# A change to a kernel

A Trainium2 kernel in raw Bass. Each change is traced through the code before it is run; then its result is given, and at the end why.

## The inputs

The reference program's inputs, by name, type and shape:

~~~text
x: float32 [16, 128, 512]
ctx_1024: float32 [16, 2048, 512]
L0_xattn_wq: float32 [512, 512]
L0_xattn_bq: float32 [512]
L0_xattn_wk: float32 [512, 512]
L0_xattn_bk: float32 [512]
L0_xattn_wv: float32 [512, 512]
L0_xattn_bv: float32 [512]
L0_xattn_wo: float32 [512, 512]
L0_xattn_bo: float32 [512]
L0_attn_in_proj_w: float32 [2048, 512]
L0_attn_conv_w: float32 [1024, 4]
L0_attn_conv_b: float32 [1024]
L0_attn_x_proj_w: float32 [64, 1024]
L0_attn_dt_proj_w: float32 [1024, 32]
L0_attn_dt_proj_b: float32 [1024]
L0_attn_A_log: float32 [1024, 16]
L0_attn_D: float32 [1024]
L0_attn_out_proj_w: float32 [512, 1024]
L0_attn_mlp_w1: float32 [2048, 512]
L0_attn_mlp_b1: float32 [2048]
L0_attn_mlp_w2: float32 [512, 2048]
L0_attn_mlp_b2: float32 [512]
L0_attn_norm1_w: float32 [512]
L0_ffn_cond: float32 [4, 2048, 256]
L0_ffn_mask: float32 [4, 2048]
L0_ffn_W_shared: float32 [512, 512]
L0_ffn_W_expert: float32 [512, 512]
L0_ffn_W_gate: float32 [512, 7]
L0_ffn_bias: float32 [512]
~~~

## The kernel

This version passes the check below. Parts that the changes do not touch are left out, as marked.

~~~python
from contextlib import ExitStack
import numpy as np
import concourse.bass as bass
from concourse import mybir
F32 = mybir.dt.float32
F32R = mybir.dt.float32r
ALU = mybir.AluOpType
ACT = mybir.ActivationFunctionType
AX = mybir.AxisListType
P = 128
LN_EPS = 1e-5
RMS_EPS = 1e-6
class Chain:
    def __init__(self, eng, sem):
        self.eng, self.sem, self.base, self.n = eng, sem, 0, 0
# ... lines 16 to 24 left out
def cross_attention(nc, x, wq_t, bq, ctx_t, wk_t, wv_t, bk, bv, bo, q_dram, attn_dram, x_dram, heads, semaphores):
# ... lines 26 to 47 left out
    with ExitStack() as ctx:
        def sb(name, shape, dt=F32):
            return ctx.enter_context(nc.sbuf_tensor(name, shape, dt))
        def sem(name):
            return semaphores.enter_context(nc.semaphore(name))
# ... lines 53 to 118 left out
        def block_cols(s):
            return slice(s * block_keys, (s + 1) * block_keys)
        def head_rows(j):
            return slice(j * hd, (j + 1) * hd)
# ... lines 123 to 186 left out
        def run_gpsimd(pool):
# ... lines 188 to 195 left out
            def low_part(n, slot):
                pool.wait_ge(c_hi_ready, n + 1)
                pool.tensor_tensor(c_lo[:, slot], c_raw[:], c_hi[:, slot].bitcast(F32),
                                   ALU.subtract).then_inc(c_lo_ready, 1)
# ... lines 200 to 222 left out
        def run_scalar(act):
            act.sem_inc(v_ready, chunks)
            def high_queries(i):
                for b in range(group):
                    act.wait_ge(turned, i * group + b + 1)
                    act.copy(xn_hi[i % 2][:, :, b * P:(b + 1) * P],
# ... lines 229 to 244 left out
            def batch(i):
                for s in range(blocks):
# ... lines 247 to 251 left out
                    for r in range(per_block):
# ... lines 253 to 257 left out
                        act.copy(v_sb[:, s * per_block + r, :], value_bank(s, r)).then_inc(v_ready, 1)
                for t in range(tiles):
# ... lines 260 to 266 left out
                    if t == 0:
                        act.wait_ge(proj_ready, (i + 1) * blocks * 2 * chunks)
                        act.copy(v_sb[:, tiles - 1, :], value_bank(blocks - 1, per_block - 1)).then_inc(v_ready, 1)
            with act.Fori(0, batches) as i:
                batch(i)
        def run_vector(dve):
# ... lines 273 to 277 left out
            def split_weights(n, loaded, hi, lo):
                dve.wait_ge(loaded, 16)
                raw = v_sb[:, n * chunks:(n + 1) * chunks, :]
                dve.tensor_copy(hi[:], raw).then_inc(weights_high, 1)
                dve.wait_ge(weights_high, n + 1)
                dve.tensor_tensor(lo[:], raw, hi[:].bitcast(F32), ALU.subtract).then_inc(weights_split, 1)
# ... lines 284 to 286 left out
            def normalise(i):
# ... lines 288 to 299 left out
                for b in range(group):
                    ins = dve.tensor_scalar(xn[:, b, :], x_sb[i][:, b, :], moments[:, b, 0:1],
                                            rstd[:, b:b + 1], ALU.subtract, ALU.mult)
                ins.then_inc(xn_ready, 1)
            def low_queries(i):
                for b in range(group):
                    cols = slice(b * P, (b + 1) * P)
                    dve.wait_ge(xn_hi_ready, i * group + b + 1)
                    dve.tensor_tensor(xn_lo[i % 2][:, :, cols], turned_ps[:, b, :].rearrange("p (k t) -> p k t", t=P),
                                      xn_hi[i % 2][:, :, cols].bitcast(F32), ALU.subtract).then_inc(xn_lo_ready, 1)
# ... lines 310 to 314 left out
            dve.tensor_tensor(wq_lo, wq, wq_hi.bitcast(F32), ALU.subtract).then_inc(wq_split, 1)
# ... lines 316 to 324 left out
            def split_queries(i):
# ... lines 326 to 328 left out
                dve.tensor_tensor(q_lo[:], q_raw[:], q_hi[:].bitcast(F32), ALU.subtract).then_inc(q_split, 1)
            def low_keys(n, s, g):
                dve.wait_ge(k_hi_ready, n * chunks + g + 1)
                dve.scalar_tensor_tensor(k_lo[:, g, block_cols(s)], proj[:, g % 2, :], bk_sb[:, g:g + 1],
                                         k_hi[:, g, block_cols(s)].bitcast(F32), ALU.add, ALU.subtract
# ... lines 334 to 341 left out
            def divide(i, g):
                n = i * chunks + g
                qs = slice(g * queries, (g + 1) * queries)
# ... lines 345 to 401 left out
        def run_tensor(pe):
# ... lines 403 to 413 left out
            def project_queries(i, g):
                if i * chunks + g >= 2:
                    pe.wait_ge(q_ready, i * chunks + g - 1)
                cols = slice(g * P, (g + 1) * P)
                for n, (w, a) in enumerate(((wq_hi, xn_hi), (wq_lo, xn_hi), (wq_hi, xn_lo))):
# ... lines 419 to 448 left out
            def project_k(i, s, g, first):
# ... lines 450 to 459 left out
                gs = slice(g * P, (g + 1) * P)
# ... lines 461 to 464 left out
            def project_v(i, s, r, part=None):
# ... lines 466 to 474 left out
                rs = slice(r * P, (r + 1) * P)
# ... lines 476 to 495 left out
            def score_tile(i, t):
                ts = slice(t * P, (t + 1) * P)
# ... lines 498 to 508 left out
                for g in range(chunks):
                    for n, (k_part, q_part) in enumerate(((k_hi, q_hi), (k_hi, q_lo), (k_lo, q_hi))):
# ... lines 511 to 582 left out
def mamba(nc, x, attn_dram, wo_t, w_in_t, conv_w, conv_b, w_x_t, w_dt_t, dt_b, a_log, d_skip,
# ... lines 584 to 586 left out
    taps = conv_w.shape[2]
    rank = w_dt_t.shape[0]
    states = a_log.shape[2]
    chunks, inner_chunks = width // P, inner // P
    group = 2
    steps = batches // group
    T = group * seq
    pairs = inner_chunks // 2
    SG = 2
    groups = states // SG
    units = groups * pairs
    rows = rank + 2 * states
    half = inner_chunks // 2
# ... lines 600 to 618 stand in the diff
        def sb(name, shape, dt=F32):
            return ctx.enter_context(nc.sbuf_tensor(name, shape, dt))
        def psum(name, shape):
            return ctx.enter_context(nc.psum_tensor(name, shape, F32))
        def sem(name):
            return semaphores.enter_context(nc.semaphore(name))
        xn = sb("b_xn", [P, 2, group, width])
        conv_w_sb, conv_b_sb = sb("b_conv_w", [P, inner_chunks, taps]), sb("b_conv_b", [P, inner_chunks])
        a_neg, d_sb = sb("b_a", [P, inner_chunks, states]), sb("b_d", [P, inner_chunks])
        ident = sb("b_ident", [P, P])
        zeros = sb("b_zeros", [P, SG * 2 * group])
        stats, moments = sb("b_stats", [P, group, 6]), sb("b_moments", [P, group, 2])
        eps_ln, eps_rms = sb("b_eps_ln", [P, group]), sb("b_eps_rms", [P, group])
# ... lines 632 to 668 left out
        x_product, tap_ready, x_taken = sem("b_x_product"), sem("b_tap_ready"), sem("b_x_taken")
# ... lines 670 to 697 left out
        def x_bank(n):
            return n % 3
        def z_bank(n):
            return 1 if n == 0 else 2
        def on_pool(i):
            return POOL_C_LAST if i == steps - 1 else POOL_C
        def wait_for_c_product(eng, i, m):
            if m in on_pool(i):
                eng.wait_ge(y_part_pool, i * len(POOL_C) + on_pool(i).index(m) + 1)
            else:
                made = [n for n in range(m + 1) if n not in on_pool(i)]
                eng.wait_ge(y_part, i * (units - len(POOL_C)) + len(made))
# ... lines 710 to 716 left out
        def run_sync(sp, store_last, wait_for_scores, load_first):
# ... lines 718 to 721 left out
            for half_k in range(2):
                wait_for_scores(half_k)
                ks = slice(half_k * chunks // 2, (half_k + 1) * chunks // 2)
                sp.dma_start(wo[:, ks], wo_v[:, ks]).then_inc(wo_loaded, 16)
# ... lines 726 to 760 left out
            def body(i, par, first, last):
# ... lines 762 to 773 left out
                else:
                    sp.wait_ge(dt_ready, i * 2 + 1)
                    sp.wait_ge(z_product, steps * pairs)
                    load_first(lambda unit: sp.wait_ge(scanned, i * units + unit + 1),
                               lambda unit: sp.wait_ge(summed, i * units + unit + 1 + 4))
# ... lines 779 to 796 left out
        def run_gpsimd(pool, in_last_step):
# ... lines 798 to 812 left out
            def norm_rstd(j):
# ... lines 814 to 818 left out
                pool.tensor_tensor(shift_ln[:], zeros[:, 0:group], shift_ln[:], ALU.subtract).then_inc(shift_ready, 1)
# ... lines 820 to 825 left out
            def rounding_error(j, h):
                pool.wait_ge(rounded, j * 2 + h + 1)
                pool.tensor_tensor(e_neg[h], e_neg[h], e_round[h], ALU.subtract).then_inc(low_ready, 1)
# ... lines 829 to 838 left out
            def make_dt_u(j, par, p):
                pool.wait_ge(dt_ready, j * 2 + p // 2 + 1)
                pool.wait_ge(u_ready, j + 1)
                pair = slice(2 * p, 2 * p + 2)
# ... lines 843 to 846 left out
            def body(i, par, first, last):
                j = i + 1
                for m in range(units):
# ... lines 850 to 861 left out
                    if m == POOL_DT_U1:
                        make_dt_u(i, par, 1)
                    if m == POOL_DT_H1:
                        make_dt(i, par, 1)
                    if m == POOL_DT_U2:
                        make_dt_u(i, par, 2)
                    if m == POOL_DT_U3:
                        make_dt_u(i, par, 3)
                    if not first and m == POOL_OUT:
                        weigh_out(i - 1)
                    if not last:
                        if m == POOL_RSTD:
                            norm_rstd(j)
                        if m in POOL_LOW:
                            rounding_error(j, POOL_LOW.index(m))
# ... lines 877 to 883 left out
        def run_scalar(act, in_last_step, attention_done):
# ... lines 885 to 904 left out
            def take_turned(j):
                for b in range(group):
                    act.wait_ge(turned, j * group + b + 1)
                    act.copy(xn_t[:, :, b * P:(b + 1) * P],
                             work[:, b, :].rearrange("p (k t) -> p k t", t=P)).then_inc(xn_t_ready, 1)
            def tap(j, par, n):
                act.wait_ge(x_product, j * pairs + n + 1)
                for cc in range(2):
                    c = 2 * n + cc
                    ins = act.activation(u[:, par, c, :], work[:, x_bank(n), cc * T:(cc + 1) * T], ACT.Identity,
                                         bias=conv_b_sb[:, c:c + 1], scale=conv_w_sb[:, c, taps - 1:taps])
                ins.then_inc(tap_ready, 1)
            def silu_u(j, par):
                for h in range(2):
                    act.wait_ge(x_taken, j * pairs + (h + 1) * (pairs // 2))
                    hc = slice(h * half, (h + 1) * half)
                    ins = act.activation(u[:, par, hc, :], u[:, par, hc, :], ACT.Silu)
                ins.then_inc(u_ready, 1)
            def take_z(j, par, n):
                act.wait_ge(z_product, j * pairs + n + 1)
                act.copy(gate[par][:, 2 * n:2 * n + 2, :],
# ... lines 926 to 929 left out
            def take_dbc(j, first):
# ... lines 931 to 933 left out
                act.copy(dt_low[0:rank, :], work[0:rank, 0, 0:T])
                act.copy(bc_rows[rank:rows, :], work[rank:rows, 0, 0:T]).then_inc(dbc_ready, 1)
# ... lines 936 to 955 left out
            def begin_sums(i, par, p):
                act.wait_ge(y_ready, i * pairs + p + 1)
                for cc in range(2):
                    c = 2 * p + cc
                    ins = act.activation(y_ps[:, cc * T:(cc + 1) * T], u[:, par, c, :], ACT.Copy, scale=d_sb[:, c:c + 1])
# ... lines 961 to 980 left out
            def body(i, par, first, last):
                j = i + 1
                for m in range(units):
# ... lines 984 to 997 left out
                    act.copy(slot[:, :, 0], zeros[:])
                    for s in range(SG):
                        for cc in range(2):
                            c, q = 2 * p + cc, (s * 2 + cc) * group
# ... lines 1002 to 1004 left out
                    if m == ACT_LOG1:
# ... lines 1006 to 1008 left out
                    if first:
                        if m in ACT_FIRST_Z:
                            take_z(i, par, 1 + ACT_FIRST_Z.index(m))
                    else:
                        if m == ACT_SQUARES:
                            take_squares(i - 1)
                        if m == ACT_SCALE:
# ... lines 1016 to 1019 left out
                    if m == ACT_XN:
                        layernorm(j, 1 - par)
                    if m == ACT_XN_T:
                        take_turned(j)
                    if m in ACT_TAP:
                        tap(j, 1 - par, ACT_TAP.index(m))
                    if m == ACT_U:
# ... lines 1027 to 1029 left out
                    if m in ACT_ABS:
                        take_t(j, 1 - par, ACT_ABS.index(m))
                    if m in ACT_EXP:
                        exp_of_abs(j, ACT_EXP.index(m))
                    if m in ACT_ROUND:
                        round_sum(j, ACT_ROUND.index(m))
                    if m == ACT_LOG0:
                        log(j, 0)
                    if m in ACT_Z:
                        take_z(j, 1 - par, ACT_Z.index(m))
# ... lines 1040 to 1042 left out
        def run_vector(dve, divide_last):
# ... lines 1044 to 1055 left out
            def convolve(j, par, n):
                dve.wait_ge(tap_ready, j * pairs + n + 1)
                for shift in range(1, taps):
                    for cc in range(2):
                        c = 2 * n + cc
                        out = by_batch(u[:, par, c, :])[:, :, shift:]
                        src = by_batch(work[:, x_bank(n), cc * T:(cc + 1) * T])[:, :, 0:seq - shift]
# ... lines 1063 to 1067 left out
            def rounding_error(j, h):
                dve.wait_ge(rounded, j * 2 + h + 1)
                dve.tensor_tensor(e_neg[h], e_neg[h], e_round[h], ALU.subtract).then_inc(low_ready, 1)
# ... lines 1071 to 1079 left out
            def end_pair(i, par, p):
                dve.wait_ge(summed, i * units + (p + 1) * groups + 4)
                dve.wait_ge(gate_ready, i + 1)
                pair = slice(2 * p, 2 * p + 2)
# ... lines 1084 to 1107 left out
            def body(i, par, first, last):
                j = i + 1
                chain.base, chain.n = (i + 1) * FRONT_LINKS, 0
                for m in range(units):
# ... lines 1112 to 1135 left out
                    if m in DVE_X1:
                        add_heads(j, DVE_X1.index(m), 2)
                    if m in DVE_CONV:
                        convolve(j, 1 - par, DVE_CONV.index(m))
# ... lines 1140 to 1143 left out
        def run_tensor(pe, values_last):
# ... lines 1145 to 1156 left out
                                    stop=(g == chunks - 1))
                ins.then_inc(o_ready, 1)
            def turn(j, par):
                pe.wait_ge(xn_ready, j + 1)
                if j >= 2:
                    pe.wait_ge(sum_ready, (j - 1) * group)
                for b in range(group):
                    for k in range(chunks):
                        ins = pe.transpose(work[:, b, k * P:(k + 1) * P], xn[:, par, b, k * P:(k + 1) * P], ident[:])
                    ins.then_inc(turned, 1)
            def project_in(bank, cc, col):
                for k in range(chunks):
# ... lines 1169 to 1182 stand in the diff
                        pe.wait_ge(x_taken, j * pairs + n + 2)
                    else:
                        pe.wait_ge(z_taken, j * pairs + n)
                ins = project_in(z_bank(n), cc, inner + (2 * n + cc) * P)
                if cc == 1:
                    ins.then_inc(z_product, 1)
            def project_x(j, par):
                pe.wait_ge(u_ready, j + 1)
                for c in range(inner_chunks):
                    ins = pe.matmul(work[0:rows, 0, 0:T], w_x[:, c], u[:, par, c, :],
                                    start=(c == 0), stop=(c == inner_chunks - 1))
                ins.then_inc(dbc_product, 1)
# ... lines 1195 to 1208 left out
                    pe.wait_ge(out_loaded, OUT_LOADED)
                    pe.wait_ge(t_taken, (i + (1 if last else 2)) * 2)
                for b in range(group):
                    for c in (2 * p, 2 * p + 1):
                        ins = pe.matmul(work[:, b, :], gate[par][:, c, b * P:(b + 1) * P], w_out[:, c, :],
                                        start=(c == 0), stop=(c == inner_chunks - 1))
                    if p == pairs - 1:
                        ins.then_inc(out_ready, 1)
            def front(j, par):
                for b in range(group):
                    project_heads(j, b, True)
                values_last()
# ... lines 1221 to 1227 stand in the diff
                pe.wait_ge(loaded, LOADED)
                project_x(j, par)
                for h in range(2):
                    project_dt(j, h)
                for n in range(1, pairs):
                    for cc in range(2):
                        project_in_z(j, n, cc)
            def body(i, par, first, last):
                j = i + 1
                for m in range(units):
                    p, g = m // groups, m % groups
                    if g == 0:
                        pe.wait_ge(y_begun, i * pairs + p + 1)
                    wait_for_c_product(pe, i, m)
                    for s in range(SG):
                        ins = pe.matmul(y_ps[:], ident[:], drive[:, m % 4, s].rearrange("p c t -> p (c t)"),
                                        start=False, stop=(g == groups - 1 and s == SG - 1), skip_group_check=True)
                    ins.then_inc(summed, 1)
                    if not first and m == PE_OUT_LAST:
                        project_out(i - 1, 1 - par, pairs - 1, False)
                    if not last:
                        if m in PE_HEADS:
# ... lines 1250 to 1257 stand in the diff
                            project_dt(j, PE_DT.index(m))
                        if m in PE_IN_Z:
                            project_in_z(j, PE_IN_Z.index(m) // 2, PE_IN_Z.index(m) % 2)
                    if m in PE_OUT:
                        project_out(i, par, PE_OUT.index(m), last)
            run_steps(pe, front, body, lambda: None)
            def sum_added(eng):
                eng.wait_ge(sum_ready, steps * group)
            return lambda: project_out(steps - 1, 1, pairs - 1, True), sum_added
        return run_sync, run_gpsimd, run_scalar, run_vector, run_tensor
def feed_forward(nc, x1_dram, zm_dram, w1_t, b1, w2_t, b2, norm_w, w_gate, w_shared_t, w_expert_t, bias, out, semaphores):
    batches, _, width = x1_dram.shape
    hidden = w2_t.shape[0]
    gates = w_gate.shape[1]
    chunks, hidden_chunks = width // P, hidden // P
    group = 2
    steps = batches // group
    T = group * P
    LOWEST = -3.4e38
    LAG = 3
    GATES_READY = 3
    piece = 2
    pieces = hidden_chunks // piece
# ... lines 1281 to 1286 stand in the diff
        def sb(name, shape, dt=F32):
            return ctx.enter_context(nc.sbuf_tensor(name, shape, dt))
        def psum(name, shape):
            return ctx.enter_context(nc.psum_tensor(name, shape, F32))
        def sem(name):
            return semaphores.enter_context(nc.semaphore(name))
        mix = sb("c_mix", [P, group, width])
        b2_sb, norm_sb, bias_sb = sb("c_b2", [P, width]), sb("c_norm", [P, width]), sb("c_bias", [P, width])
        w_g, w_g_parts = sb("c_w_g", [P, chunks, gates]), sb("c_w_g_parts", [P, chunks, 2, 8], F32R)
        mean_sq = sb("c_mean_sq", [P, group])
        rms_rstd, rstd = sb("c_rms_rstd", [P, group]), sb("c_rstd", [P, group])
        stats, moments = sb("c_stats", [P, group, 6]), sb("c_moments", [P, group, 2])
        top = sb("c_top", [P, group, 8])
# ... lines 1300 to 1303 left out
        with nc.sbuf_tensor("c_w1_raw", [P, chunks, hidden], F32) as w1_raw:
# ... lines 1305 to 1309 left out
        logits, b1_sb = sb("c_logits", [P, group, 8]), sb("c_b1", [P, hidden_chunks])
        zm = sb("c_zm", [P, 2, group, width])
        zm_hi, zm_lo = sb("c_zm_hi", [P, chunks, T], F32R), sb("c_zm_lo", [P, chunks, T], F32R)
        w2_hi = sb("c_w2_hi", [P, hidden_chunks, width], F32R)
        with nc.sbuf_tensor("c_w2_raw", [P, hidden_chunks, width], F32) as w2_raw:
            pass
        w2_lo = sb("c_w2_lo", [P, hidden_chunks, width], F32R)
        w_s_hi = sb("c_w_s_hi", [P, chunks, width], F32R)
        with nc.sbuf_tensor("c_w_s_raw", [P, chunks, width], F32) as w_s_raw:
            pass
        w_s_lo = sb("c_w_s_lo", [P, chunks, width], F32R)
        w_e_hi = sb("c_w_e_hi", [P, chunks, width], F32R)
        with nc.sbuf_tensor("c_w_e_raw", [P, chunks, width], F32) as w_e_raw:
            pass
        w_e_lo = sb("c_w_e_lo", [P, chunks, width], F32R)
        with nc.sbuf_tensor("c_squares", [P, width], F32) as squares_raw:
# ... lines 1326 to 1328 left out
        with nc.sbuf_tensor("c_h", [P, 4, T], F32) as h:
            pass
        h_lo = sb("c_h_lo", [P, 4, T], F32R)
        xf = sb("c_xf", [P, group, width])
        out_sb = x1 = xf
        squares = squares_raw[:]
        acc = psum("c_acc", [P, group, 512])
        experts_ps = psum("c_experts_ps", [P, 2, 512])
        turned_ps = psum("c_turned_ps", [P, group, 512])
        ring = psum("c_ring", [P, 2, 512])
        ready = sem("c_ready")
        zm_loaded, x1_loaded = sem("c_zm_loaded"), sem("c_x1_loaded")
        w1_loaded = (sem("c_w1_even_loaded"), sem("c_w1_odd_loaded"))
        w2_loaded = (sem("c_w2_even_loaded"), sem("c_w2_odd_loaded"))
        consts_loaded, experts_loaded = sem("c_consts_loaded"), sem("c_experts_loaded")
        b1_loaded, w1_high = sem("c_b1_loaded"), sem("c_w1_high")
        w1_split, w2_high, w2_split = sem("c_w1_split"), sem("c_w2_high"), sem("c_w2_split")
        zm_turned, zm_hi_ready, zm_lo_ready = sem("c_zm_turned"), sem("c_zm_hi_ready"), sem("c_zm_lo_ready")
        h_product, h_ready = sem("c_h_product"), sem("c_h_ready")
        h_hi_ready, h_lo_ready = sem("c_h_hi_ready"), sem("c_h_lo_ready")
        h_used = sem("c_h_used")
        zm_biased = sem("c_zm_biased")
        mix_ready, squared, rms_ready = sem("c_mix_ready"), sem("c_squared"), sem("c_rms")
        x2_ready = sem("c_x2_ready")
        moments_ready, rstd_ready, xf_ready = sem("c_moments_ready"), sem("c_rstd_ready"), sem("c_xf_ready")
        xf_turned, xf_hi_ready, xf_lo_ready = sem("c_xf_turned"), sem("c_xf_hi_ready"), sem("c_xf_lo_ready")
        experts_high, experts_split = sem("c_experts_high"), sem("c_experts_split")
        gate_ready, gate_taken, w_g_split = sem("c_gate_ready"), sem("c_gate_taken"), sem("c_w_g_split")
        logits_ready, exp_ready = sem("c_logits_ready"), sem("c_exp_ready")
        ffn_ready, ffn_taken = sem("c_ffn_ready"), sem("c_ffn_taken")
        out_stored = sem("c_out_stored")
        dve_order = sem("c_dve_order")
        x1_v, zm_v, out_v = (t.rearrange("(s b) t d -> s t b d", b=group) for t in (x1_dram, zm_dram, out))
# ... lines 1362 to 1370 left out
        def piece_cols(n):
            return slice(n * piece * P, (n + 1) * piece * P)
        def piece_rows(n):
            return slice(n * piece, (n + 1) * piece)
        def load_w2(sp, n):
            sp.dma_start(w2_raw[:, piece_rows(n), :], w2_v[:, piece_rows(n), :]).then_inc(w2_loaded[n % 2], 16)
        def load_first(sp, wait_for_scan, wait_for_sum):
            for n in range(pieces):
# ... lines 1379 to 1387 left out
        def high_w1(act, m):
            if m in ACT_HIGH:
                n = ACT_HIGH.index(m)
                act.wait_ge(w1_loaded[n % 2], (n // 2 + 1) * 16)
                act.copy(w1_hi[:, :, piece_cols(n)], w1_raw[:, :, piece_cols(n)]).then_inc(w1_high, 1)
        def low_w1(pool, n):
            cols = piece_cols(n)
            pool.wait_ge(w1_high, n + 1)
            pool.tensor_tensor(w1_lo[:, :, cols], w1_raw[:, :, cols], w1_hi[:, :, cols].bitcast(F32),
                               ALU.subtract).then_inc(w1_split, 1)
        def first_low_w1(pool, m):
            if m in POOL_LOW:
                low_w1(pool, POOL_LOW.index(m))
        def run_sync(sp, store_last_zm):
# ... lines 1402 to 1404 left out
            for n in range(2, pieces):
# ... lines 1406 to 1411 left out
            sp.dma_start(w_s_raw[:], w_shared_t.rearrange("(k p) o -> p k o", p=P)).then_inc(experts_loaded, 16)
            sp.dma_start(x1[:], x1_v[0]).then_inc(x1_loaded, 16)
            for dst, src in ((w_g[:], w_gate.rearrange("(k p) o -> p k o", p=P)),
                             (w_e_raw[:], w_expert_t.rearrange("(k p) o -> p k o", p=P))):
                sp.dma_start(dst, src).then_inc(experts_loaded, 16)
# ... lines 1417 to 1430 left out
            sp.wait_ge(out_stored, 16 * (steps + group))
        CONSTS_LOADED, EXPERTS_LOADED = 3 * 16, 3 * 16
        def run_gpsimd(pool, weigh_last):
            pool.memset(ident[:], 0.0).then_inc(ready, 1)
            pool.memset(eps_ln[:], LN_EPS).then_inc(ready, 1)
            pool.memset(eps_rms[:], RMS_EPS).then_inc(ready, 1)
            pool.memset(minus_half[:], -0.5).then_inc(ready, 1)
            pool.memset(logits[:], LOWEST).then_inc(ready, 1)
            pool.wait_ge(ready, 5)
            pool.affine_select(out=ident[:], in_=ident[:], compare_op=ALU.not_equal, fill=1.0, base=0,
                               pattern=[[-1, P]], channel_multiplier=1).then_inc(ready, 1)
            for n in range(len(POOL_LOW), pieces):
                low_w1(pool, n)
            def low_w2(n):
                rows = piece_rows(n)
                pool.wait_ge(w2_high, n + 1)
                pool.tensor_tensor(w2_lo[:, rows, :], w2_raw[:, rows, :], w2_hi[:, rows, :].bitcast(F32),
                                   ALU.subtract).then_inc(w2_split, 1)
            low_w2(0)
            low_w2(1)
# ... lines 1451 to 1456 stand in the diff
                        ks = slice(2 * n, 2 * n + 2)
                        pool.wait_ge(experts_high, 2 * e + n + 1)
                        pool.tensor_tensor(lo[:, ks, :], raw[:, ks, :], hi[:, ks, :].bitcast(F32),
                                           ALU.subtract).then_inc(experts_split, 1)
            def make_rstd(n, out, variance, eps, done, at=slice(0, group)):
                pool.tensor_tensor(out[:, at], variance, eps[:, at], ALU.add).then_inc(done, 1)
                pool.wait_ge(done, n * 2 + 1)
                pool.tensor_tensor(out[:, at], out[:, at], minus_half[:, at], ALU.pow).then_inc(done, 1)
            def tail(t):
                ones = [slice(b, b + 1) for b in range(group)]
                for b in range(group):
                    pool.wait_ge(squared, t * group + b + 1)
                    make_rstd(t + b, rms_rstd, mean_sq[:, ones[b]], eps_rms, rms_ready, ones[b])
                for b in range(group):
                    pool.wait_ge(moments_ready, t + b + 1)
                    make_rstd(t + b, rstd, moments[:, ones[b], 1], eps_ln, rstd_ready, ones[b])
            def body(t, par, first, last):
                pool.wait_ge(consts_loaded, CONSTS_LOADED)
                pool.wait_ge(zm_turned, (t + 1) * group)
# ... lines 1476 to 1482 stand in the diff
                pool.wait_ge(squared, (t + 1) * group)
                make_rstd(t, rms_rstd, mean_sq[:], eps_rms, rms_ready)
                pool.wait_ge(moments_ready, t + 1)
                make_rstd(t, rstd, moments[:, :, 1], eps_ln, rstd_ready)
            run_steps(pool, body)
        def run_scalar(act, take_last_squares, scale_last):
            act.sem_inc(h_ready, 2)
            def take_zm(i):
                for b in range(group):
                    act.wait_ge(zm_turned, i * group + b + 1)
                    act.copy(zm_hi[:, :, b * P:(b + 1) * P],
                             turned_ps[:, b, :].rearrange("p (k t) -> p k t", t=P)).then_inc(zm_hi_ready, 1)
            def take_squares(t):
                for b in range(group):
                    act.wait_ge(mix_ready, t * group + b + 1 + group)
                    act.activation(squares, mix[:, b, :], ACT.Square, scale=float(width) ** -0.5,
                                   accum_out=mean_sq[:, b:b + 1]).then_inc(squared, 1)
                    act.wait_ge(squared, t * group + b + 1)
            def take_xf(t):
                for b in range(group):
                    act.wait_ge(xf_turned, t * group + b + 1)
                    cols, turned = slice(b * P, (b + 1) * P), turned_ps[:, b, :].rearrange("p (k t) -> p k t", t=P)
                    act.copy(xf_hi[:, :, cols], turned).then_inc(xf_hi_ready, 1)
            def exponentials(t):
                act.wait_ge(logits_ready, t + 1)
                for b in range(group):
# ... lines 1509 to 1514 stand in the diff
            def body(i, par, first, last):
                for m in range(hidden_chunks):
                    act.wait_ge(h_product, i * hidden_chunks + m + 1)
                    act.wait_ge(h_used, i * hidden_chunks + m + 1)
# ... lines 1519 to 1526 stand in the diff
                    if m == ACT_XF:
                        take_xf(i - 1)
                    if m == ACT_EXP:
                        exponentials(i - 1)
                if not last:
                    take_zm(i + 1)
            def tail(t):
                take_squares(t)
                take_xf(t)
                for b in range(group):
                    act.wait_ge(logits_ready, t + b + 1)
                    act.activation(exps[:, b, :], top[:, b, :], ACT.Exp, bias=neg_top[:, b:b + 1],
                                   accum_out=exp_sum[:, b:b + 1]).then_inc(exp_ready, 1)
            run_steps(act, body)
            tail(steps - 1)
        def run_vector(dve, add_last_input):
            chain = Chain(dve, dve_order)
            dve.sem_inc(h_lo_ready, 4)
            dve.sem_inc(mix_ready, group)
            dve.sem_inc(ffn_taken, 1)
            dve.wait_ge(ready, 6)
            TAIL_LINKS = group + 11
# ... lines 1549 to 1566 stand in the diff
                    dve.wait_ge(zm_hi_ready, i * group + b + 1)
                    dve.tensor_tensor(zm_lo[:, :, cols], turned_ps[:, b, :].rearrange("p (k t) -> p k t", t=P),
                                      zm_hi[:, :, cols].bitcast(F32), ALU.subtract).then_inc(zm_lo_ready, 1)
            def split_h(i, m):
                n = i * hidden_chunks + m
                dve.wait_ge(h_ready, n + 1 + 2)
                dve.wait_ge(h_used, n + 1)
                dve.tensor_copy(h_hi[:, m % 4, :], h[:, m % 4, :]).then_inc(h_hi_ready, 1)
                dve.wait_ge(h_hi_ready, n + 1)
                dve.tensor_tensor(h_lo[:, m % 4, :], h[:, m % 4, :], h_hi[:, m % 4, :].bitcast(F32),
                                  ALU.subtract).then_inc(h_lo_ready, 1)
            def add_mlp(t, par):
                dve.wait_ge(h_used, (t + 1) * hidden_chunks + 4)
# ... lines 1580 to 1599 left out
            def make_xf(t):
                dve.wait_ge(rstd_ready, t * 2 + 2)
                dve.wait_ge(out_stored, t * 16 + 16)
                for b in range(group):
                    ins = dve.tensor_scalar(xf[:, b, :], mix[:, b, :], moments[:, b, 0:1], rstd[:, b:b + 1],
                                            ALU.subtract, ALU.mult)
# ... lines 1606 to 1609 left out
            def split_xf(t, b):
                cols = slice(b * P, (b + 1) * P)
                dve.wait_ge(xf_hi_ready, t * group + b + 1)
                dve.tensor_tensor(xf_lo[:, :, cols], turned_ps[:, b, :].rearrange("p (k t) -> p k t", t=P),
                                  xf_hi[:, :, cols].bitcast(F32), ALU.subtract).then_inc(xf_lo_ready, 1)
            def take_gate(t):
                dve.wait_ge(gate_ready, t + 1)
                parts = turned_ps[:, 0, 0:group * 16].rearrange("p (b n e) -> p b n e", n=2, e=8)
                chain(dve.tensor_copy(logits[:, :, 0:gates], parts[:, :, 0, 0:gates]))
                dve.tensor_tensor(logits[:, :, 0:gates], logits[:, :, 0:gates], parts[:, :, 1, 0:gates], ALU.add
# ... lines 1620 to 1627 left out
                dve.wait_ge(exp_ready, t + 1)
                chain(dve.reciprocal(exp_sum[:], exp_sum[:]))
                chain(dve.tensor_tensor(two[:], exps[:, :, 0:2], exp_sum[:].unsqueeze(2).to_broadcast([P, group, 2]),
                                        ALU.mult))
                chain(dve.tensor_reduce(two_sum[:], two[:], AX.X, ALU.add))
                chain(dve.reciprocal(two_sum[:], two_sum[:]))
                chain(dve.tensor_tensor(two[:], two[:], two_sum[:].unsqueeze(2).to_broadcast([P, group, 2]), ALU.mult))
                chain(dve.tensor_reduce(token_weight[:], two[:], AX.X, ALU.add))
            def finish(t, b):
                dve.wait_ge(ffn_ready, t * group + b + 1)
                chain(dve.scalar_tensor_tensor(out_sb[:, b, :], experts_ps[:, 1, :], token_weight[:, b:b + 1],
                                               mix[:, b, :], ALU.mult, ALU.add))
# ... lines 1640 to 1659 stand in the diff
                        dve.wait_ge(consts_loaded, CONSTS_LOADED)
                    if m == DVE_X2:
                        make_x2(i - 1)
                    if m == DVE_XF:
                        make_xf(i - 1)
                    if m == DVE_LOW:
                        for b in range(group):
                            split_xf(i - 1, b)
                    if m == DVE_GATE:
                        take_gate(i - 1)
                    if m == DVE_WEIGHTS:
                        weigh(i - 1)
                    if m in DVE_OUT:
                        finish(i - 1, DVE_OUT.index(m))
# ... lines 1674 to 1676 left out
            def tail(t, par):
                ones = [slice(b, b + 1) for b in range(group)]
                def add(b):
                    dve.wait_ge(h_used, (t + 1) * hidden_chunks + 4 - (2 if b == 0 else 0))
# ... lines 1681 to 1694 left out
                def normalise(b):
                    dve.wait_ge(rstd_ready, (t + b) * 2 + 2)
                    dve.wait_ge(out_stored, t * 16 + 16)
                    dve.tensor_scalar(xf[:, b, :], mix[:, b, :], moments[:, b, 0:1], rstd[:, b:b + 1],
                                      ALU.subtract, ALU.mult).then_inc(xf_ready, 1)
# ... lines 1700 to 1702 left out
                def choose(b):
                    dve.wait_ge(gate_ready, t + b + 1)
                    parts = turned_ps[:, b, 0:16].rearrange("p (n e) -> p n e", e=8)
                    chain(dve.tensor_copy(logits[:, b, 0:gates], parts[:, 0, 0:gates]))
                    dve.tensor_tensor(logits[:, b, 0:gates], logits[:, b, 0:gates], parts[:, 1, 0:gates], ALU.add
# ... lines 1708 to 1747 left out
        def run_tensor(pe, project_last_out, sum_added):
# ... lines 1749 to 1759 left out
            def first_product(i, m, first):
                if m == 0:
                    pe.wait_ge(zm_lo_ready, (i + 1) * group)
                if first and m % piece == 0:
                    pe.wait_ge(w1_split, m // piece + 1)
                pe.wait_ge(h_ready, i * hidden_chunks + m + 1)
                cols = slice(m * P, (m + 1) * P)
                for n, (w, z) in enumerate(((w1_hi, zm_hi), (w1_lo, zm_hi), (w1_hi, zm_lo))):
# ... lines 1768 to 1771 left out
            def second_product(i, m, first):
# ... lines 1773 to 1776 left out
                if first and m % piece == 0:
                    pe.wait_ge(w2_split, m // piece + 1)
                pe.wait_ge(h_lo_ready, i * hidden_chunks + m + 1 + 4)
                for b in range(group):
                    rows = slice(b * P, (b + 1) * P)
                    for n, (a, w) in enumerate(((h_hi, w2_hi), (h_lo, w2_hi), (h_hi, w2_lo))):
                        ins = pe.matmul(acc[:, b, :], a[:, m % 4, rows], w[:, m, :], start=(m == 0 and n == 0),
                                        stop=(m == hidden_chunks - 1 and n == 2))
# ... lines 1785 to 1791 left out
            def gate(t):
                pe.wait_ge(w_g_split, GATES_READY)
                pe.wait_ge(xf_lo_ready, (t + 1) * group)
                for b in range(group):
                    cols, at = slice(b * P, (b + 1) * P), b * 16
                    for k in range(chunks):
                        pe.matmul(turned_ps[:, 0, at:at + 16], xf_hi[:, k, cols],
                                  w_g_parts[:, k].rearrange("p n e -> p (n e)"), start=(k == 0), stop=False)
                    for k in range(chunks):
                        ins = pe.matmul(turned_ps[:, 0, at:at + 8], xf_lo[:, k, cols], w_g_parts[:, k, 0, :],
                                        start=False, stop=(k == chunks - 1))
                ins.then_inc(gate_ready, 1)
            def shared(t, b):
                pe.wait_ge(ffn_taken, t * group + b + 1)
                pe.wait_ge(experts_split, 4)
                cols = slice(b * P, (b + 1) * P)
                for n, (a, w) in enumerate(((xf_hi, w_s_hi), (xf_hi, w_s_lo), (xf_lo, w_s_hi))):
# ... lines 1809 to 1811 left out
            def expert(t, b):
                cols = slice(b * P, (b + 1) * P)
                for n, (a, w) in enumerate(((xf_hi, w_e_hi), (xf_hi, w_e_lo), (xf_lo, w_e_hi))):
# ... lines 1815 to 1820 left out
            def body(i, par, first, last):
                for m in range(hidden_chunks):
# ... lines 1823 to 1827 left out
                    if m == PE_TURN:
# ... lines 1829 to 1831 left out
                    if m in PE_SHARED:
                        shared(i - 1, PE_SHARED.index(m))
                    if m in PE_EXPERT:
                        expert(i - 1, PE_EXPERT.index(m))
# ... lines 1836 to 1838 left out
                for m in range(hidden_chunks - LAG, hidden_chunks):
                    second_product(i, m, first)
            def tail(t):
                def last_products(b):
                    for m in range(hidden_chunks - LAG, hidden_chunks):
                        pe.wait_ge(h_lo_ready, t * hidden_chunks + m + 1 + 4)
                        for n, (a, w) in enumerate(((h_hi, w2_hi), (h_lo, w2_hi), (h_hi, w2_lo))):
                            ins = pe.matmul(acc[:, b, :], a[:, m % 4, b * P:(b + 1) * P], w[:, m, :], start=False,
                                            stop=(m == hidden_chunks - 1 and n == 2))
# ... lines 1848 to 1853 left out
                def gate_one(b):
                    cols = slice(b * P, (b + 1) * P)
                    pe.wait_ge(xf_lo_ready, t * group + b + 1)
                    for k in range(chunks):
                        pe.matmul(turned_ps[:, b, 0:16], xf_hi[:, k, cols],
                                  w_g_parts[:, k].rearrange("p n e -> p (n e)"), start=(k == 0), stop=False)
                    for k in range(chunks):
                        ins = pe.matmul(turned_ps[:, b, 0:8], xf_lo[:, k, cols], w_g_parts[:, k, 0, :],
                                        start=False, stop=(k == chunks - 1))
                    ins.then_inc(gate_ready, 1)
                def products(out, b, steps_of, first, last):
                    for n, (a, w) in enumerate(steps_of):
# ... lines 1866 to 1869 left out
                def expert_high(b):
# ... lines 1871 to 1873 left out
                    products(tail_banks(b)[1], b, ((xf_hi, w_e_hi), (xf_hi, w_e_lo)), True, False)
                def experts_rest(b):
                    shared_ps, expert_ps = tail_banks(b)
                    products(expert_ps, b, ((xf_lo, w_e_hi),), False, True).then_inc(ffn_ready, 1)
                    products(shared_ps, b, ((xf_hi, w_s_hi), (xf_hi, w_s_lo), (xf_lo, w_s_hi)), True, True
# ... lines 1879 to 1968 left out
~~~

## The check

Each version is built for the chip and then run in the instruction-level simulator with its race detector on. The run must end, and the outputs must be finite and agree with the reference within bounds. A version can fail by a data race, a semaphore race, a deadlock, NaN or inf, wrong values, a read of memory that it has not written, or a refusal by the build. The simulator fills memory that was never written with NaN and refuses most reads of bytes that still belong to an earlier tile.

## Change 1, to the kernel above

~~~diff
--- before.py
+++ after.py
@@ -600,19 +600,20 @@
     LAST_PAIR_AT = units - groups
     assert seq == P and inner_chunks == 2 * chunks == 8 and rows == 64 and pairs == 4 and taps == 4
     assert steps % 2 == 0 and rank % 32 == 0
-    PE_HEADS, PE_OUT_LAST, PE_TURN, PE_IN_X, PE_X, PE_DT = (0, 2), 3, 6, (8, 9, 10, 12), 16, (18, 21)
+    PE_HEADS, PE_OUT_LAST, PE_TURN, PE_X, PE_DT = (0, 2), 3, 5, 16, (18, 21)
+    PE_IN_X = (5, 7, 8, 8, 9, 9, 12, 12)
     PE_IN_Z, PE_OUT = (13, 14, 15, 17, 22, 23, 25, 26), (27, 29, 31)
-    POOL_DT_U1, POOL_DT_H1, POOL_DT_U2, POOL_DT_U3, POOL_RSTD, POOL_OUT = 0, 3, 6, 8, 5, 11
+    POOL_DT_U1, POOL_DT_H1, POOL_DT_U2, POOL_DT_U3, POOL_RSTD, POOL_OUT = 0, 3, 6, 8, 7, 11
     POOL_LOW = (26, 31)
     POOL_DT_H0 = 30
-    ACT_LOG1, ACT_SQUARES, ACT_XN, ACT_XN_T, ACT_SCALE, ACT_TAP, ACT_U = 1, 8, 7, 9, 13, (11, 12, 14, 16), 17
+    ACT_LOG1, ACT_SQUARES, ACT_XN, ACT_XN_T, ACT_SCALE, ACT_TAP, ACT_U = 1, 8, 6, 7, 13, (11, 12, 14, 16), 17
     ACT_Z, ACT_DBC, ACT_ABS, ACT_EXP = (18, 20, 26, 29), 19, (22, 25), (23, 28)
     ACT_ROUND, ACT_LOG0, ACT_GATE = (24, 30), 27, 4
     ACT_FIRST_Z = (0, 1, 2)
     DVE_SUM, DVE_X1, DVE_CONV = 5, (2, 4), (11, 12, 13, 15)
     Y_BEGIN = (2, 10, 18, 26)
     LATE_GROUPS = 3
-    POOL_C, POOL_C_LAST = (10, 11, 12, 17, 19), (9, 12, 26, 28)
+    POOL_C, POOL_C_LAST = (10, 11, 12, 14, 17, 19), (9, 12, 26, 28)
     C_BEHIND = 2
     bc_dram = nc.dram_tensor("bc_scratch", (steps, 2 * states, T), F32).ap()
     with ExitStack() as ctx:
@@ -1169,14 +1170,14 @@
                     ins = pe.matmul(work[:, bank, cc * T:(cc + 1) * T], w_in[:, k, col:col + P],
                                     xn_t[:, k, :], start=(k == 0), stop=(k == chunks - 1))
                 return ins
-            def project_in_x(j, n):
-                if n == 0:
+            def project_in_x(j, n, cc):
+                if n == 0 and cc == 0:
                     pe.wait_ge(xn_t_ready, (j + 1) * group)
-                if n == 3:
+                if n == 3 and cc == 0:
                     pe.wait_ge(x_taken, j * pairs + 1)
-                for cc in range(2):
-                    ins = project_in(x_bank(n), cc, (2 * n + cc) * P)
-                ins.then_inc(x_product, 1)
+                ins = project_in(x_bank(n), cc, (2 * n + cc) * P)
+                if cc == 1:
+                    ins.then_inc(x_product, 1)
             def project_in_z(j, n, cc):
                 if cc == 0:
                     if n < 2:
@@ -1221,7 +1222,8 @@
                 turn(j, par)
                 pe.wait_ge(x_half_loaded, X_HALF_LOADED)
                 for n in range(pairs):
-                    project_in_x(j, n)
+                    for cc in range(2):
+                        project_in_x(j, n, cc)
                 pe.wait_ge(z_half_loaded, Z_HALF_LOADED)
                 for cc in range(2):
                     project_in_z(j, 0, cc)
@@ -1250,8 +1252,9 @@
                             project_heads(j, PE_HEADS.index(m), False)
                         if m == PE_TURN:
                             turn(j, 1 - par)
-                        if m in PE_IN_X:
-                            project_in_x(j, PE_IN_X.index(m))
+                        for n, unit in enumerate(PE_IN_X):
+                            if unit == m:
+                                project_in_x(j, n // 2, n % 2)
                         if m == PE_X:
                             project_x(j, 1 - par)
                         if m in PE_DT:
@@ -1281,6 +1284,7 @@
     assert gates == 7 and steps % 2 == 0
     PE_TURN, PE_GATE, PE_SHARED, PE_EXPERT = 6, 8, (9, 12), (11, 13)
     ACT_SQUARES, ACT_XF, ACT_EXP, ACT_SCALE = 1, 7, 10, 2
+    ACT_EXPERTS = (12, 13, 14, 15)
     ACT_HIGH, POOL_LOW, LATE = (8, 9, 10, 11, 12, 13, 14, 15), (14, 17, 20, 23), 25
     DVE_ADD, DVE_X2, DVE_XF, DVE_LOW, DVE_GATE, DVE_WEIGHTS, DVE_OUT = 0, 3, 5, 7, 9, 11, (11, 14)
     with ExitStack() as ctx:
@@ -1451,6 +1455,12 @@
             weigh_last()
             for n in range(2, pieces):
                 low_w2(n)
+            def clear_gate():
+                pool.memset(w_g_parts[:].bitcast(F32), 0.0).then_inc(w_g_split, 1)
+            def low_gate():
+                pool.wait_ge(w_g_split, 2)
+                pool.tensor_tensor(w_g_parts[:, :, 1, 0:gates], w_g[:], w_g_parts[:, :, 0, 0:gates].bitcast(F32),
+                                   ALU.subtract).then_inc(w_g_split, 1)
             def low_experts():
                 for e, (raw, hi, lo) in enumerate(((w_s_raw, w_s_hi, w_s_lo), (w_e_raw, w_e_hi, w_e_lo))):
                     for n in range(2):
@@ -1476,7 +1486,9 @@
                 pool.tensor_tensor(zm[:, par], zm[:, par], b2_sb[:].unsqueeze(1).to_broadcast([P, group, width]),
                                    ALU.add).then_inc(zm_biased, 1)
                 if first:
+                    clear_gate()
                     low_experts()
+                    low_gate()
                 if last:
                     tail(t)
                     return
@@ -1509,6 +1521,17 @@
                     ins = act.activation(exps[:, b, :], top[:, b, :], ACT.Exp, bias=neg_top[:, b:b + 1],
                                          accum_out=exp_sum[:, b:b + 1])
                 ins.then_inc(exp_ready, 1)
+            def high_w2(n):
+                act.wait_ge(w2_loaded[n % 2], (n // 2 + 1) * 16)
+                act.copy(w2_hi[:, piece_rows(n), :], w2_raw[:, piece_rows(n), :]).then_inc(w2_high, 1)
+            def high_expert(n):
+                act.wait_ge(experts_loaded, EXPERTS_LOADED)
+                raw, hi = ((w_s_raw, w_s_hi), (w_e_raw, w_e_hi))[n // 2]
+                ks = slice(n % 2 * 2, n % 2 * 2 + 2)
+                act.copy(hi[:, ks, :], raw[:, ks, :]).then_inc(experts_high, 1)
+            def high_gate():
+                act.wait_ge(w_g_split, 1)
+                act.copy(w_g_parts[:, :, 0, 0:gates], w_g[:]).then_inc(w_g_split, 1)
             take_zm(0)
             take_last_squares()
             act.wait_ge(b1_loaded, 16)
@@ -1519,8 +1542,14 @@
                     act.activation(h[:, m % 4, :], ring[:, m % 2, 0:T], ACT.Gelu,
                                    bias=b1_sb[:, m:m + 1]).then_inc(h_ready, 1)
                     if first:
+                        if m % piece == 0 and m // piece + 2 < pieces:
+                            high_w2(m // piece + 2)
                         if m == ACT_SCALE:
                             scale_last()
+                        if m in ACT_EXPERTS:
+                            high_expert(ACT_EXPERTS.index(m))
+                        if m == ACT_EXPERTS[-1]:
+                            high_gate()
                         continue
                     if m == ACT_SQUARES:
                         take_squares(i - 1)
@@ -1549,18 +1578,6 @@
             def high_w2(n):
                 dve.wait_ge(w2_loaded[n % 2], (n // 2 + 1) * 16)
                 dve.tensor_copy(w2_hi[:, piece_rows(n), :], w2_raw[:, piece_rows(n), :]).then_inc(w2_high, 1)
-            def high_experts():
-                dve.wait_ge(experts_loaded, EXPERTS_LOADED)
-                for raw, hi in ((w_s_raw, w_s_hi), (w_e_raw, w_e_hi)):
-                    for n in range(2):
-                        dve.tensor_copy(hi[:, 2 * n:2 * n + 2, :], raw[:, 2 * n:2 * n + 2, :]).then_inc(experts_high, 1)
-            def split_gate():
-                dve.memset(w_g_parts[:].bitcast(F32), 0.0).then_inc(w_g_split, 1)
-                dve.wait_ge(w_g_split, 1)
-                dve.tensor_copy(w_g_parts[:, :, 0, 0:gates], w_g[:]).then_inc(w_g_split, 1)
-                dve.wait_ge(w_g_split, 2)
-                dve.tensor_tensor(w_g_parts[:, :, 1, 0:gates], w_g[:], w_g_parts[:, :, 0, 0:gates].bitcast(F32),
-                                  ALU.subtract).then_inc(w_g_split, 1)
             def split_zm(i):
                 for b in range(group):
                     cols = slice(b * P, (b + 1) * P)
@@ -1640,20 +1657,15 @@
                 dve.tensor_tensor(out_sb[:, b, :], out_sb[:, b, :], experts_ps[:, 0, :], ALU.add
                                   ).then_inc(ffn_taken, 1)
             split_zm(0)
+            high_w2(0)
             add_last_input()
-            for n in range(2):
-                high_w2(n)
+            high_w2(1)
             def body(i, par, first, last):
                 if not first:
                     chain.base, chain.n = (i - 1) * TAIL_LINKS, 0
                 for m in range(hidden_chunks):
                     split_h(i, m)
                     if first:
-                        if m % piece == 0 and m // piece + 2 < pieces:
-                            high_w2(m // piece + 2)
-                        if m == hidden_chunks - 1:
-                            high_experts()
-                            split_gate()
                         continue
                     if m == DVE_ADD:
                         add_mlp(i - 1, 1 - par)
~~~

### Trace

1. Hunks in order.
   - Mamba schedule constants: PE_TURN 5, PE_IN_X now eight half-product units, POOL_RSTD 7, ACT_XN 6, ACT_XN_T 7, POOL_C gains unit 14.
   - `project_in_x` is split by `cc` and increments `x_product` at `cc == 1`; `front` and `body` follow it. PSUM `work` banks 0 to 2.
   - ACT_EXPERTS = (12, 13, 14, 15) is new.
   - Pool gains `clear_gate` and `low_gate`, called around `low_experts`. Buffer `w_g_parts`, semaphore `w_g_split`.
   - ScalarE gains `high_w2`, `high_expert`, `high_gate`. Buffers `w2_hi`, `w_s_hi`, `w_e_hi`, `w_g_parts`; semaphores `w2_high`, `experts_high`, `w_g_split`.
   - VectorE loses `high_experts`, `split_gate` and `high_w2` for pieces 2 and up. It keeps `high_w2(0)`, now before `add_last_input()`, and `high_w2(1)` after it.

2. Half products. `enumerate(PE_IN_X)` gives (0,0) at unit 5, (0,1) at 7, (1,0) and (1,1) at 8, (2,0) and (2,1) at 9, (3,0) and (3,1) at 12. All eight calls occur in order, and `x_product` rises by 4 per step, as `tap` expects with `j * pairs + n + 1`. Bank 0 for n = 3 waits `x_taken >= j * pairs + 1` at its first half. TensorE issues matmuls in order, so the increment on the second half covers the first.

3. Does bank 0 get overwritten by (0,0) while ScalarE still reads the transposes? Its wait is `xn_t_ready >= (j + 1) * group`, raised by both copies in `take_turned`. That closes banks 0 and 1. Bank 2 is reached after the same wait. ScalarE's queue is FIFO, so its `take_z` at unit 29 of the previous body precedes those copies.

4. Can the new units stall in a cycle? TensorE, after its sum for unit 5, waits for ScalarE unit 7. ScalarE at unit 6 runs `layernorm`, which presumably needs Pool's `norm_rstd` at unit 7. Pool's first C product is unit 10 (9 in the last step), and `drive` has four slots, so products through unit 9 need sums only through unit 5, which TensorE has issued. The printed lines show no cycle; Pool lines 850 to 861 and the ScalarE unit waits are left out.

5. Pool unit 14. `wait_for_c_product` gives a y_part_pool target of `i*6 + index + 1`. Unit 14 has index 3, hence `i*6 + 4`. For VectorE, 32 - 6 = 26 products per full step. The short last list affects only the last step, whose base is still `i*6`. The counts agree, given producers that follow `on_pool`.

6. Gate split. Pool memset raises `w_g_split` to 1; ScalarE waits 1 and raises it to 2; Pool waits 2 and raises it to 3; TensorE waits GATES_READY = 3. Each increment waits for the one before it. ScalarE reads `w_g` after `high_expert` waited `experts_loaded >= 48`, all three DMAs. Pool reads it through that chain. All operands are in SBUF, so the engines may access them.

7. Is the earlier Pool memset of `w_g_parts` safe against Mamba's tail? Pool first passes `low_w2(7)`, waiting `w2_high >= 8`. With eight increments in all, that needs ScalarE's piece 7 at m = 10, later on its FIFO than `scale_last` at m = 2, and VectorE's piece 1, after `add_last_input`. The total of 8 is unambiguous.

8. Experts. ScalarE raises `experts_high` 1 to 4 at m = 12 to 15, in the order `2 * e + n + 1` which Pool awaits. ScalarE is the only producer left. No fault here.

9. Now `w2_high`. VectorE increments it for pieces 0 and 1; ScalarE increments it for pieces 2 to 7. Pool's `low_w2(n)` waits `pool.wait_ge(w2_high, n + 1)`, a count that names piece n only if the increments arrive in piece order. Is ScalarE's piece 2 ordered after VectorE's piece 1?
   - VectorE: `split_zm(0)`, `high_w2(0)`, `add_last_input()`, `high_w2(1)`, then the body.
   - ScalarE at m = 0: `h_product >= 1`, `h_used >= 1`, GELU, then `w2_loaded[0] >= 32`, copy, increment.

10. Follow each wait. `h_product` 1 comes from `first_product(0, 0)`, which needs `zm_lo_ready >= 2` (from `split_zm(0)`, before both VectorE pieces), `w1_split >= 1` and `h_ready >= 1` (pre-raised by 2). `h_used >= 1` appears to be pre-raised: `add_mlp` and `split_h` count it with an offset of 4. If TensorE also waits `sum_added`, that is an event inside `add_last_input`, still before `high_w2(1)`. None covers the end of piece 1.

11. Could the load of piece 2 supply the order? SP's loop at lines 1402 to 1411 is left out. A guard on the even semaphore or on piece 0 would order piece 2 after piece 0 only; separate even and odd semaphores fit such a guard. Whether it goes further is not printed. On the printed lines the order is missing.

12. Does it hold at m = 2, piece 3? TensorE's `first_product(0, 2)` waits `h_ready >= 3`, ScalarE's own GELU 0. The second product lags by 3, so no `h_lo_ready` wait has occurred. ScalarE's `h_used >= 3` is again within the initial 4. Piece 3 is also unordered with piece 1. From m = 4 on, reuse of the four slots of `h` goes through TensorE's second product and `split_h(0)`, after `high_w2(1)`.

13. Consequence. With VectorE held in `high_w2(1)`, which waits for its own load, `w2_high` can reach 2 by piece 0 plus piece 2. Pool's `low_w2(1)` then passes and reads `w2_hi` piece 1, still unwritten, and overwrites the raw bytes, since `w2_lo` reuses `w2_raw`. The wait for 2 can be met by different increments: a semaphore race, with a data race on piece 1 behind it. Before the change all eight increments came from VectorE in order.

14. Weighing. The Mamba moves and the gate chain close by their waits. The mixed `w2_high` producers do not: the wait for 2 is ambiguous whatever the actual timing, and the detector should report that before the data accesses behind it. The remaining doubt is the unseen SP guard. Forecast: a semaphore race on `w2_high`.

Verdict before the run: it fails with a semaphore race (chance of passing: 15 in 100).

### Result

The version failed with a semaphore race.

~~~text
SemaphoreRace: Activation (I-4510) increments semaphore 223:c_w2_high from 2 to 3 and is not ordered after Pool (I-1679)'s wait for it >= 2, which can be met by DVE (I-7943) (incremented it to 2) and also by this update: on hardware the wait may pass after either.
~~~

## Trying a fix

Steps 9 to 13 found this fault: Activation's piece 2 raises `c_w2_high` from 2 to 3, unordered after Pool's wait for 2, which DVE's piece 1 should meet. The repair must put ScalarE's increments after both of VectorE's; a wait in ScalarE's `high_w2` covers pieces 2 to 7.

~~~diff
--- before.py
+++ after.py
@@ -1523,4 +1523,5 @@
                 ins.then_inc(exp_ready, 1)
             def high_w2(n):
+                act.wait_ge(w2_high, 2)
                 act.wait_ge(w2_loaded[n % 2], (n // 2 + 1) * 16)
                 act.copy(w2_hi[:, piece_rows(n), :], w2_raw[:, piece_rows(n), :]).then_inc(w2_high, 1)
~~~

ScalarE cannot raise `w2_high` before VectorE has raised it twice, so each Pool count names its piece. The new risk is a cycle at m = 0: ScalarE now waits for `high_w2(1)`, which VectorE issues behind `add_last_input()`, before `scale_last`. Likely neither needs `scale_last`, since the printed Mamba units put the sum before squares and scale; the load of piece 1 is left out. A fault in the moved expert or gate work may still be hidden. Chance of passing: 84 in 100.

The patched version passed the check.

The run confirms that one wait suffices under this check, and that the cycle feared at m = 0 does not occur; the patched version was not run on a chip. The wait cures the fault but adds more order than the data need: ScalarE's piece 2, and the GELUs queued behind it, now wait for VectorE's piece 1. That overlap is given up. A separate semaphore for ScalarE's pieces, awaited in Pool's `low_w2`, would keep it. So the try's word "must" is too strong: ScalarE's increments have to follow VectorE's only while both engines raise the one semaphore that Pool counts, and even then an order after Pool's wait would do instead.

## Why change 1 failed

The rule comes from the message: an increment that a wait for at least a count did not count, but by which it can also be met, must be ordered after that wait, or after the increments that it counted. ScalarE's piece 2 was ordered after neither. Before the change all eight increments came from VectorE's one stream, in piece order. The fault can matter on a chip too: the Trainium skill's overview page says that engines run independently and synchronise only through semaphores, so Pool could read piece 1 of `w2_hi` before its copy and write `w2_lo` over raw bytes VectorE still needs.

The trace in hindsight. Steps 9 to 13 decided it, and they hold in what the verdict rests on. One detail of step 10 is false: of the two waits it cites, only `add_mlp` adds 4 to its target on `h_used`, while `split_h` waits for plain `n + 1`. This does not touch the verdict. Recounted: pieces 2 to 7 fall at m = 0, 2, 4, 6, 8, 10, eight increments in all; unit 14 has index 3 in `POOL_C`; 32 - 6 = 26.

Step 10's initial value of `h_used` was inferred, step 4 left ScalarE's and Pool's unit waits open, and step 11 left the SP loop open. The result settles step 11: whatever stands there gives no such order. The patched version's pass shows that the Mamba moves and the gate chain meet the check together with the rest. No data race of the kind that step 13 puts behind the fault is reported for the patched version.

To carry over. When part of a series of increments moves to another engine, check that every counted wait on that semaphore still names one set of increments. Order the other producer's increments after the wait or after the increments that it counts, or give each producer its own semaphore.
